# Wider dispatch table rows with zeroed padding, and a smaller blank tile for the table fill

A Trainium2 kernel in raw Bass, reviewed for correctness before it was run.

## The reference

~~~python
import numpy as np
import jax
import jax.numpy as jnp
def _softmax(x, axis=-1):
    return jax.nn.softmax(x, axis=axis)
def _gelu(x):
    return jax.nn.gelu(x, approximate=True)
def _silu(x):
    return jax.nn.silu(x)
def _sigmoid(x):
    return jax.nn.sigmoid(x)
def _layernorm(x, axis=-1, eps=1e-05):
    m = jnp.mean(x, axis=axis, keepdims=True)
    v = jnp.var(x, axis=axis, keepdims=True)
    return (x - m) / jnp.sqrt(v + eps)
def _scatter_add(tgt, idx, src, axis=0):
    return tgt.at[idx].add(src)
def _segment_sum(src, seg, n):
    return jax.ops.segment_sum(src, seg, n)
kernel_name = 'mk_seq_postln_d1_jaxref_r8_d7ed37'
def setup_inputs(seed: int=0):
    np.random.seed(seed)
    _w = jnp.asarray
    def _L0_attn_setup():
        import jax, jax.numpy as jnp
        from jax import lax
        import numpy as np
        D_MODEL = 128
        K = 32
        K_Q = 4
        N_ANCHOR = 4
        N_DECAY = K - N_ANCHOR
        M = 8
        KS = 4
        H = D_MODEL // K
        N_REP = K // K_Q
        DIM_K = D_MODEL
        DIM_DECAY = K
        DIM_Q = K_Q * H * M * 2
        TOTAL = DIM_K + DIM_DECAY + DIM_Q
        B, L = (2, 256)
        key = jax.random.key(seed)
        ks = jax.random.split(key, 8)
        x = jax.random.normal(ks[0], (B, L, D_MODEL), jnp.float32)
        W_in = jax.random.normal(ks[1], (D_MODEL, TOTAL), jnp.float32) * D_MODEL ** (-0.5)
        conv_k = jax.random.normal(ks[2], (KS, 1, DIM_K + DIM_DECAY), jnp.float32) * 0.3
        grid = np.linspace(-np.pi / 3, np.pi / 3, M)
        theta = jnp.asarray(np.tile(grid.reshape(1, 1, 1, 1, M), (1, 1, K, H, 1)), jnp.float32)
        decay_slopes = jnp.log(jnp.exp(jnp.asarray(np.geomspace(0.001, 0.1, N_DECAY), jnp.float32)) - 1.0)
        anchor_slopes = jnp.log(jnp.exp(jnp.asarray(np.geomspace(0.01, 0.1, N_ANCHOR), jnp.float32)) - 1.0)
        score_scale = jnp.ones((K,), jnp.float32)
        lim = float(np.sqrt(6.0 / (H + H)))
        W_re = jax.random.uniform(ks[3], (H, H), jnp.float32, -lim, lim)
        W_im = jax.random.uniform(ks[4], (H, H), jnp.float32, -lim, lim)
        norm_scale = jnp.ones((2 * H,), jnp.float32)
        W_out = jax.random.normal(ks[5], (D_MODEL, D_MODEL), jnp.float32) * D_MODEL ** (-0.5)
        return dict(x=x, W_in=W_in, conv_k=conv_k, theta=theta, decay_slopes=decay_slopes, anchor_slopes=anchor_slopes, score_scale=score_scale, W_re=W_re, W_im=W_im, norm_scale=norm_scale, W_out=W_out)
    _L0_attn_in = _L0_attn_setup()
    def _L0_ffn_setup():
        import jax, jax.numpy as jnp
        import numpy as np
        TOP_K = 2
        def _mlp(x, w_fc, w_proj):
            return jnp.square(jax.nn.relu(x @ w_fc.T)) @ w_proj.T
        key = jax.random.key(seed)
        ks = jax.random.split(key, 6)
        B, S, D, E = (4, 256, 128, 8)
        d_ff = 4 * D
        x = jax.random.normal(ks[0], (B, S, D), dtype=jnp.float32)
        router_w = jax.random.normal(ks[1], (E, D), dtype=jnp.float32) * 0.02
        w_fc = jax.random.normal(ks[2], (E, d_ff, D), dtype=jnp.float32) * 0.02
        w_proj = jax.random.normal(ks[3], (E, D, d_ff), dtype=jnp.float32) * 0.02
        shared_fc = jax.random.normal(ks[4], (d_ff, D), dtype=jnp.float32) * 0.02
        shared_proj = jax.random.normal(ks[5], (D, d_ff), dtype=jnp.float32) * 0.02
        return {'x': x, 'router_w': router_w, 'w_fc': w_fc, 'w_proj': w_proj, 'shared_fc': shared_fc, 'shared_proj': shared_proj}
    _L0_ffn_in = _L0_ffn_setup()
    _d = {'L0_attn_x': _L0_attn_in['x'], 'L0_attn_W_in': _L0_attn_in['W_in'], 'L0_attn_conv_k': _L0_attn_in['conv_k'], 'L0_attn_theta': _L0_attn_in['theta'], 'L0_attn_decay_slopes': _L0_attn_in['decay_slopes'], 'L0_attn_anchor_slopes': _L0_attn_in['anchor_slopes'], 'L0_attn_score_scale': _L0_attn_in['score_scale'], 'L0_attn_W_re': _L0_attn_in['W_re'], 'L0_attn_W_im': _L0_attn_in['W_im'], 'L0_attn_norm_scale': _L0_attn_in['norm_scale'], 'L0_attn_W_out': _L0_attn_in['W_out'], 'L0_ffn_router_w': _L0_ffn_in['router_w'], 'L0_ffn_w_fc': _L0_ffn_in['w_fc'], 'L0_ffn_w_proj': _L0_ffn_in['w_proj'], 'L0_ffn_shared_fc': _L0_ffn_in['shared_fc'], 'L0_ffn_shared_proj': _L0_ffn_in['shared_proj']}
    _x0 = _d['L0_attn_x']
    _d['L0_attn_x'] = jax.random.normal(jax.random.fold_in(jax.random.key(seed), 1), (4, 1024, 128), dtype=_x0.dtype)
    del _x0
    return _d
def reference(L0_attn_x, L0_attn_W_in, L0_attn_conv_k, L0_attn_theta, L0_attn_decay_slopes, L0_attn_anchor_slopes, L0_attn_score_scale, L0_attn_W_re, L0_attn_W_im, L0_attn_norm_scale, L0_attn_W_out, L0_ffn_router_w, L0_ffn_w_fc, L0_ffn_w_proj, L0_ffn_shared_fc, L0_ffn_shared_proj):
    def _L0_attn_ref(x, W_in, conv_k, theta, decay_slopes, anchor_slopes, score_scale, W_re, W_im, norm_scale, W_out):
        import jax, jax.numpy as jnp
        from jax import lax
        import numpy as np
        D_MODEL = 128
        K = 32
        K_Q = 4
        N_ANCHOR = 4
        N_DECAY = K - N_ANCHOR
        M = 8
        KS = 4
        H = D_MODEL // K
        N_REP = K // K_Q
        DIM_K = D_MODEL
        DIM_DECAY = K
        DIM_Q = K_Q * H * M * 2
        TOTAL = DIM_K + DIM_DECAY + DIM_Q
        B, L = (2, 256)
        b, l, _ = x.shape
        z = x @ W_in
        z_mem = z[..., :DIM_K + DIM_DECAY]
        q_raw = z[..., DIM_K + DIM_DECAY:]
        zp = jnp.pad(z_mem, ((0, 0), (KS - 1, 0), (0, 0)))
        z_mem = lax.conv_general_dilated(zp, conv_k, window_strides=(1,), padding='VALID', dimension_numbers=('NWC', 'WIO', 'NWC'), feature_group_count=DIM_K + DIM_DECAY)
        k_val = z_mem[..., :DIM_K].reshape(b, l, K, H)
        s_raw = z_mem[..., -K:].reshape(b, l, K, 1)
        q = q_raw.reshape(b, l, K_Q, H, M, 2)
        q_re, q_im = (q[..., 0], q[..., 1])
        pos = jnp.arange(l, dtype=jnp.float32)
        slopes_d = jax.nn.softplus(decay_slopes).reshape(1, 1, N_DECAY, 1)
        dist = jnp.maximum(jnp.float32(l - 1) - pos, 0.0)
        lw_d = -slopes_d * dist[None, :, None, None]
        slopes_a = jax.nn.softplus(anchor_slopes).reshape(1, 1, N_ANCHOR, 1)
        lw_a = -slopes_a * pos[None, :, None, None]
        log_tw = jnp.concatenate([lw_d, lw_a], axis=2)
        log_p = jnp.clip(score_scale[None, None, :, None] * s_raw, -20.0, 20.0)
        p_w = jnp.exp(log_p + log_tw)
        phi = k_val[..., None] * theta
        re_k = jnp.cos(phi)
        im_k = jnp.sin(phi)
        den = jnp.cumsum(p_w[..., 0], axis=1)
        pwb = p_w[..., None]
        num_re = jnp.cumsum(pwb * re_k, axis=1)
        num_im = jnp.cumsum(pwb * im_k, axis=1)
        inv = lax.rsqrt(jnp.maximum(den, 0.0001))
        inv = (inv * inv)[..., None, None]
        s_re = (num_re * inv).reshape(b, l, K_Q, N_REP, H, M)
        s_im = (num_im * inv).reshape(b, l, K_Q, N_REP, H, M)
        qr = q_re.reshape(b, l, K_Q, 1, H, M)
        qi = q_im.reshape(b, l, K_Q, 1, H, M)
        out_re = jnp.sum(s_re * qr + s_im * qi, axis=-1).reshape(b, l, K, H)
        out_im = jnp.sum(s_im * qr - s_re * qi, axis=-1).reshape(b, l, K, H)
        y_re = out_re * norm_scale[:H] * jnp.diagonal(W_re)
        y_im = out_im * norm_scale[H:] * jnp.diagonal(W_im)
        y = jax.nn.silu((y_re + y_im).reshape(b, l, DIM_K))
        return y @ W_out
    def _L0_ffn_ref(x, router_w, w_fc, w_proj, shared_fc, shared_proj):
        import jax, jax.numpy as jnp
        import numpy as np
        TOP_K = 2
        def _mlp(x, w_fc, w_proj):
            return jnp.square(jax.nn.relu(x @ w_fc.T)) @ w_proj.T
        B, S, D = x.shape
        E = router_w.shape[0]
        T = B * S
        flat = x.reshape(T, D)
        logits = flat @ router_w.T
        probs = jax.nn.softmax(logits.astype(jnp.float32), axis=-1)
        topk_p, topk_i = jax.lax.top_k(probs, TOP_K)
        topk_w = (topk_p / jnp.maximum(topk_p.sum(-1, keepdims=True), 1e-09)).astype(flat.dtype)
        combine = jnp.zeros((T, E), dtype=flat.dtype)
        combine = combine.at[jnp.arange(T)[:, None], topk_i].add(topk_w)
        out = jnp.zeros_like(flat)
        for e in range(E):
            out = out + _mlp(flat, w_fc[e], w_proj[e]) * combine[:, e:e + 1]
        out = out + _mlp(flat, shared_fc, shared_proj)
        return out.reshape(B, S, D)
    x = L0_attn_x
    x = _layernorm(x + _L0_attn_ref(x, L0_attn_W_in, L0_attn_conv_k, L0_attn_theta, L0_attn_decay_slopes, L0_attn_anchor_slopes, L0_attn_score_scale, L0_attn_W_re, L0_attn_W_im, L0_attn_norm_scale, L0_attn_W_out), axis=-1)
    x = _layernorm(x + _L0_ffn_ref(x, L0_ffn_router_w, L0_ffn_w_fc, L0_ffn_w_proj, L0_ffn_shared_fc, L0_ffn_shared_proj), axis=-1)
    return x
_drawn_inputs = setup_inputs
def setup_inputs(seed=0):
    import zlib
    import numpy as np
    out = dict(_drawn_inputs(seed))
    spreads = {'L0_attn_score_scale': (1.0, 0.6), 'L0_attn_norm_scale': (1.0, 0.2)}
    factors = {'L0_attn_anchor_slopes': 35.712,
     'L0_ffn_router_w': 3.247,
     'L0_ffn_w_fc': 3.095,
     'L0_ffn_w_proj': 2.816}
    for name, (base, spread) in spreads.items():
        noise = np.random.default_rng([zlib.crc32(name.encode()), seed]).standard_normal(out[name].shape)
        drawn = base * np.exp(spread * noise) if base else spread * noise
        out[name] = jnp.asarray(drawn.astype(out[name].dtype))
    for name, factor in factors.items():
        out[name] = (out[name] * factor).astype(out[name].dtype)
    return out
~~~

## The kernel before

This version passed the check below.

Parts that the change does not touch are left out, as marked.

~~~python
from collections import namedtuple
from contextlib import ExitStack
import concourse.bass as bass
from concourse import mybir
ALU = mybir.AluOpType
ACT = mybir.ActivationFunctionType
AX = mybir.AxisListType
F32 = mybir.dt.float32
F32R = mybir.dt.float32r
I32 = mybir.dt.int32
U32 = mybir.dt.uint32
P = 128
D = 128
B, L = 4, 1024
TPB = L // P
NT = B * TPB
K, H, M, KQ = 32, 4, 8, 4
REP = K // KQ
KH = K * H
HM = H * M
NF = KH * M
TAPS = 4
HALO = TAPS - 1
E, FF = 8, 512
FC = FF // P
NE = E + 1
GT = 4
BLANK = 4
KG = 64
GK = KH // KG
U = 4
NG = NT // GT
NTOK = B * L
SG = NG // 2
NCONST = 22 + GK * M + KG + TAPS * KH
ROWS = 256
FULL = -(-(2 * NTOK - E * (ROWS - 1)) // ROWS)
HALF = (2 * NTOK - FULL * ROWS + E * (P - 1)) // P
TILES = FULL + HALF
REGION = NTOK
TABLE = E * REGION + E * ROWS
RW = D + 2
XR = 3
NOWHERE = 1 << 20
ROUND = 12582912.0
TURN = 6.283185
HALF_PI = 1.5707963267948966
EPS = 1e-5
WARMING = 5
ROOT_SEED = 0x5F375A00
POWERS = (0, 1, 2, 4, 6)
STEPS = 3
MemoryStage = namedtuple("MemoryStage", "sync background scalar gpsimd tensor vector y_done y_last frac_done k_kept q_kept "
                         "prod_done later_in x_tok_in table_set fills")
DispatchStage = namedtuple("DispatchStage", "sync scalar gpsimd tensor vector sent tabled experts_in")
RoutedStage = namedtuple("RoutedStage", "sync scalar gpsimd tensor vector scattered x_kept rel_done banks kept")
FinishStage = namedtuple("FinishStage", "sync scalar gpsimd tensor vector")
def build(nc, x, x_T, w_mem, w_query, consts, dist, tabs, W_out, router_T, w_up, w_down, out):
    with ExitStack() as c:
        def sb(name, shape, dt=F32):
            return c.enter_context(nc.sbuf_tensor(name, shape, dt))
        x_tok = sb("x_tok", [P, NT, D])
        y_all = sb("y_all", [P, NT, KH])
        ident = sb("ident", [P, P])
        tri = sb("tri", [P, P])
        w_out = sb("w_out", [P, D])
        routerT = sb("routerT", [P, E])
        rows = sb("rows", [P, P + NT])
        w1 = sb("w1", [P, NE, FF])
        w2 = sb("w2", [P, NE, FC, D])
        expert = sb("expert", [1, TILES], I32)
        start = sb("start", [1, TILES], I32)
        eps = sb("eps", [P, 1])
        warm = sb("warm", [P, 1])
        table = nc.dram_tensor("table_scratch", (TABLE, RW), F32, kind="Internal").ap()
        pick_dram = nc.dram_tensor("pick_scratch", (2 * NTOK, D), F32, kind="Internal").ap()
        with ExitStack() as once:
            used_once = Setup(nc, once)
        early = Early(nc, c)
        mem = memory(nc, c, used_once, x_T, w_mem, w_query, consts, dist, tabs, W_out, router_T, x,
                     x_tok, y_all, ident, tri, rows, w_out, routerT, table)
        dis = dispatch(nc, c, early, mem, x_tok, y_all, ident, tri, rows, w_out, routerT, w_up, w_down, w1, w2,
                       expert, start, table)
        rou = routed(nc, c, dis, ident, w1, w2, expert, start, table, pick_dram)
        fin = finish(nc, c, rou, ident, y_all, eps, warm, pick_dram, out)
        block = c.enter_context(nc.Block())
        @block.sync
        def _(sp):
            mem.sync(sp)
            mem.background(sp, dis.sync)
            rou.sync(sp)
            fin.sync(sp)
        @block.scalar
        def _(act):
            tail, rest = dis.scalar(act)
            mem.scalar(act, tail)
            rest()
            rou.scalar(act)
            fin.scalar(act)
        @block.gpsimd
        def _(pool):
            tail, rest = dis.gpsimd(pool)
            mem.gpsimd(pool, tail)
            rest()
            rou.gpsimd(pool)
            fin.gpsimd(pool)
        @block.tensor
        def _(pe):
            tail, rest = dis.tensor(pe)
            mem.tensor(pe, tail)
            rest()
            rou.tensor(pe)
            fin.tensor(pe)
        @block.vector
        def _(dve):
            tail, rest = dis.vector(dve)
            reduce, invert, scale_last = mem.vector(dve, tail)
            rest(reduce, invert, scale_last)
            rou.vector(dve)
            fin.vector(dve)
class Setup:
    def __init__(self, nc, c):
        def sb(name, shape, dt=F32):
            return c.enter_context(nc.sbuf_tensor("setup_" + name, shape, dt))
        QK = KQ * HM
        self.w_in = sb("w_in", [P, KH + K])
        self.wq_raw = sb("wq_raw", [P, 2, QK])
        self.wq_t = sb("wq_t", [P, 2, QK])
        self.consts = sb("consts", [P, NCONST])
        self.theta4 = sb("theta4", [P, GK, M])
        self.dist = sb("dist", [P, L])
        self.lp = sb("lp", [P, L])
# ... lines 133 to 137 left out
class Early:
    def __init__(self, nc, c):
        def sb(name, shape, dt=F32):
            return c.enter_context(nc.sbuf_tensor("dispatch_" + name, shape, dt))
        MOST = REGION // ROWS
        self.xrow = sb("xrow", [P, 2, NT, RW])
        self.x1T = sb("x1T", [P, XR, GT, P])
        self.syT = sb("syT", [P, 2, GT * P])
# ... lines 146 to 179 left out
def memory(nc, outer, once, x_T, w_mem, w_query, consts_d, dist_d, tabs, W_out, router_T, x,
           x_tok, y_all, ident, tri, rows, w_out, routerT, table):
    with ExitStack() as c:
        def sb(name, shape, dt=F32):
            return c.enter_context(nc.sbuf_tensor("memory_" + name, shape, dt))
        def ps(name, shape):
            return c.enter_context(nc.psum_tensor("memory_" + name, shape, F32))
        def sem(name):
            return outer.enter_context(nc.semaphore("memory_" + name))
# ... lines 189 to 191 left out
        QK = KQ * HM
# ... lines 193 to 201 left out
        p_tok = sb("p_tok", [P, TPB, B, K])
        blank = sb("blank", [P, BLANK, RW])
        inv_den = sb("inv_den", [P, TPB, B, K])
        feat = sb("feat", [P, U, 2, NF])
# ... lines 206 to 265 left out
        HL = L // 2
        FILLS = TABLE // (P * BLANK)
        FIRST_FILL = 11
        CHUNKS = ((0, 256), (256, 512), (512, 1024))
        pq_v = pq[:].rearrange("p u c -> p (u c)")
        PART = CHUNKS[0][1]
        PARTS = L // PART
        z_at = [nsum[:, n * 512:n * 512 + HALO + PART] for n in range(PARTS)]
        p_at = (nsum[:, 0:256], pq_v[:, 0:256], pq_v)
        INVERT = {4: 0, 8: 1, 12: 2, 16: 3, 20: 4, 24: 5}
# ... lines 276 to 295 left out
        def background(s, weights):
            s.wait_ge(blanked, 1)
            expert, filled = 0, 0
            for i in range(GT, NT):
# ... lines 300 to 308 left out
                for n in range(filled, due):
                    s.dma_start(table[n * P * BLANK:(n + 1) * P * BLANK, :].rearrange("(p r) c -> p r c", p=P), blank[:]
                                ).then_inc(table_set, 16)
                filled = max(filled, due)
        def scalar(act, tail):
# ... lines 314 to 376 left out
            for i in range(NT):
# ... lines 378 to 392 left out
                if i == 1:
                    exp_p(1)
                    exp_p(2)
                    nc.scalar.activation(warm[:], half_pi[:], ACT.Silu)
        def gpsimd(pool, tail):
            n = [0]
            def link(ins):
                n[0] += 1
                ins.then_inc(pchain, 1)
                pool.wait_ge(pchain, n[0])
            pool.wait_ge(consts_in, 16)
            pool.wait_ge(th_scaled, 1)
            nc.gpsimd.tensor_tensor(th_f[:].rearrange("p g (k m) -> p g k m", m=M),
                                    band.unsqueeze(1).unsqueeze(3).broadcast_to([P, GK, KG, M]),
                                    theta4[:].unsqueeze(2).broadcast_to([P, GK, KG, M]), ALU.mult
                                    ).then_inc(th_made, 1)
            ex, zt, z2, acc = sp[:, 1:2], sp[:, 3:4], sp[:, 4:5], sp[:, 5:6]
            pool.wait_ge(soft_inv, 1)
            link(nc.gpsimd.tensor_tensor(zt, z2, ex, ALU.mult))
            link(nc.gpsimd.tensor_tensor(z2, zt, zt, ALU.mult))
# ... lines 413 to 416 left out
            nc.gpsimd.tensor_scalar(sp[:, 7:8], acc, sp[:, 6:7], -1.0, ALU.add, ALU.mult).then_inc(soft_done, 1)
            pool.wait_ge(coef_done, 1)
            pool.wait_ge(wq_in, 16)
            def by_h(v):
                return v.unsqueeze(1).unsqueeze(3).broadcast_to([P, KQ, H, M])
# ... lines 422 to 429 left out
            def weigh(i):
                j, b = i // B, i % B
                pool.wait_ge(p_kept, 1 if j < 2 else 2 if j < 4 else 3)
                pv = p_tok[:, j, b, :].unsqueeze(2).broadcast_to([P, K, HM])
                for h in range(2):
                    pool.wait_ge(feat_done, 2 * i + 1 + h)
                    v = feat[:, i % U, h].rearrange("p (k c) -> p k c", k=K)
                    nc.gpsimd.tensor_tensor(v, v, pv, ALU.mult).then_inc(wfeat_done, 1)
            def carry(i):
                b = i % B
                pool.wait_ge(wfeat_done, 2 * i + 2)
                pool.wait_ge(rows_kept, 2 * (i - B) + 2)
                nc.gpsimd.sem_inc(carry_due, 1)
                pool.dma_start(feat[0:1, i % U].rearrange("p h c -> p (h c)"), last_rows[32 * b + 31:32 * b + 32, :],
                               accum_op=ALU.add).then_inc(carried[b], 16)
            def scale(j):
                pool.wait_ge(red_done, GT * (j + 1))
                pool.wait_ge(inverted, j + 1)
                nc.gpsimd.tensor_tensor(
                    y_all[:, GT * j:GT * j + GT, :].rearrange("p b (k h) -> p b k h", h=H),
# ... lines 450 to 692 left out
            for i in range(NT):
                j, b = i // B, i % B
                if b % 2 == 0 and 0 < i < NT - 2:
                    q_part(i // 2)
                if i == 0:
                    read_out(0, (0,))
                if i == 2:
                    denominators(0)
                    denominators(1)
                if i + 3 < NT:
                    fraction(i + 3)
                read_out(i, (0, 1) if i else (1,))
                if i in (4, 10):
                    keep_den(i // 10)
                if i < NT - B:
                    reduce(i)
                elif i == NT - B + 1:
                    reduce(i - 1)
                if i == 0:
                    decayed(2)
                if i in INVERT:
                    invert(INVERT[i])
                if i == NT - 4:
                    q_part(NT // 2 - 1)
                tail(i)
            return reduce, invert, scale_last
        return MemoryStage(sync=sync, background=background, scalar=scalar, gpsimd=gpsimd, tensor=tensor, vector=vector,
                           y_done=y_done, y_last=y_last, frac_done=frac_done, k_kept=k_kept, q_kept=q_kept, prod_done=prod_done,
                           later_in=later_in, x_tok_in=x_tok_in, table_set=table_set, fills=FILLS)
def dispatch(nc, outer, early, mem, x_tok, y_all, ident, tri, rows, w_out, routerT, w_up, w_down, w1, w2,
             expert, start, table):
    MOST = REGION // ROWS
    LAST_REDUCES = {0: NT - 3, 1: NT - 2, 2: NT - 1}
    with ExitStack() as c:
        def sb(name, shape, dt=F32):
            return outer.enter_context(nc.sbuf_tensor("dispatch_" + name, shape, dt))
        def ps(name):
            return c.enter_context(nc.psum_tensor("dispatch_" + name, [P, GT * P], F32))
        def sem(name):
            return outer.enter_context(nc.semaphore("dispatch_" + name))
        xrow, x1T, syT, res, stats, mv = early.xrow, early.x1T, early.syT, early.res, early.stats, early.mv
        var, minus_half, root, newton = early.var, early.minus_half, early.root, early.newton
        off, lg, best, which, gap = early.off, early.lg, early.best, early.which, early.gap
        ratio, hot, sel, part, seen, base = early.ratio, early.hot, early.sel, early.part, early.seen, early.base
        hit, spot, slot, steps, fills = early.hit, early.spot, early.slot, early.steps, early.fills
        one8, whole, used, left, halves = early.one8, early.whole, early.used, early.left, early.halves
        stride, base0, past, owner, moved = early.stride, early.base0, early.past, early.owner, early.moved
        bits = early.bits
        ones_r = sb("ones_r", [P, P], F32R)
        tri_r = sb("tri_r", [P, P], F32R)
        srel = sb("srel", [P, 2, GT * P])
        shid = sb("shid", [P, 2, FC, GT * P])
        pa = ps("pa")
        pb = ps("pb")
        sph = [ps(f"sph{i}") for i in range(2)]
        spo = ps("spo")
        ps("unused")
        px = ps("px")
        plr = ps("plr")
        pl, pr = plr[:, 0:GT * E], plr[:, GT * E:2 * GT * E + E]
        shared_in = sem("shared_in")
        experts_in = sem("experts_in")
        chain = sem("chain")
        ones_set = sem("ones_set")
        silu_done = sem("silu_done")
        yT_done = sem("yT_done")
        yT_kept = sem("yT_kept")
        proj_done = sem("proj_done")
        var_done = sem("var_done")
        root_done = sem("root_done")
        x1_done = sem("x1_done")
        row_done = sem("row_done")
        xT_done = sem("xT_done")
        xT_kept = sem("xT_kept")
        log_done = sem("log_done")
        log_kept = sem("log_kept")
        gap_done = sem("gap_done")
        ratio_done = sem("ratio_done")
        sel_done = sem("sel_done")
        seen_done = sem("seen_done")
        rank_done = sem("rank_done")
        slot_done = sem("slot_done")
        weight_done = sem("weight_done")
        total_done = sem("total_done")
        up_done = sem("up_done")
        rel_done = sem("rel_done")
        hid_done = sem("hid_done")
        down_done = sem("down_done")
        added = sem("added")
        sent = [sem(f"sent{r}") for r in range(2)]
        tabled = sem("tabled")
        iota8 = rows[:, 0:E]
        token = rows[:, P:P + NT]
        def group(g):
            return slice(g * GT, (g + 1) * GT)
        def sync(sp, e):
            arrived = shared_in if e == E else experts_in
            sp.dma_start(w1[:, e], w_up[:, e]).then_inc(arrived, 16)
            sp.dma_start(w2[:, e], w_down[:, e]).then_inc(arrived, 16)
        def tensor(pe):
            def turn_y(g):
                pe.wait_ge(silu_done, g + 1)
                if g:
                    pe.wait_ge(yT_kept, g)
                else:
                    pe.wait_ge(mem.frac_done, NT)
                for t in range(GT):
                    last = nc.tensor.transpose(pa[:, t * P:(t + 1) * P], y_all[:, g * GT + t, :], ident[:])
                last.then_inc(yT_done, 1)
            def project(g):
                pe.wait_ge(yT_kept, g + 1)
                if g:
                    pe.wait_ge(var_done, g)
                else:
                    pe.wait_ge(mem.later_in, 48)
                for t in range(GT):
                    last = nc.tensor.matmul(pb[:, t * D:(t + 1) * D], syT[:, g % 2, t * P:(t + 1) * P], w_out[:],
                                            start=True, stop=True)
                last.then_inc(proj_done, 1)
            def turn_x(g):
                pe.wait_ge(x1_done, g + 1)
                if g:
                    pe.wait_ge(xT_kept, g)
                else:
                    pe.wait_ge(mem.k_kept, TPB + 1)
                for t in range(GT):
                    last = nc.tensor.transpose(px[:, t * P:(t + 1) * P], xrow[:, 0, g * GT + t, 0:D], ident[:])
                last.then_inc(xT_done, 1)
            def route(g):
                pe.wait_ge(xT_kept, g + 1)
                if g:
                    pe.wait_ge(slot_done, g)
                else:
                    pe.wait_ge(mem.q_kept, NT // 2)
                for t in range(GT):
                    last = nc.tensor.matmul(pl[:, t * E:(t + 1) * E], x1T[:, g % XR, t, :], routerT[:],
                                            start=True, stop=True)
                last.then_inc(log_done, 1)
            def rank(g):
                pe.wait_ge(sel_done, g + 1)
                pe.wait_ge(seen_done, g + 1)
                pe.wait_ge(log_kept, g + 1)
                sv = sel[:, g % 2].rearrange("p t e -> p (t e)")
                nc.tensor.matmul(pr[:, 0:GT * E], tri_r[:], sv, start=True, stop=False)
                for t in range(GT - 1):
                    nc.tensor.matmul(pr[:, (t + 1) * E:GT * E], ones_r[:],
                                     sel[:, g % 2, t:t + 1, :].broadcast_to([P, GT - 1 - t, E]), start=False, stop=False)
                nc.tensor.matmul(pr[:, 0:GT * E], ones_r[:],
                                 seen[:, g % 2].unsqueeze(1).broadcast_to([P, GT, E]), start=False, stop=True
                                 ).then_inc(rank_done, 1)
            def total():
                pe.wait_ge(seen_done, NG + 1)
                pe.wait_ge(slot_done, NG)
                nc.tensor.matmul(pr[:, GT * E:], ones_r[:], seen[:, NG % 2], start=True, stop=True).then_inc(total_done, 1)
            def up(g, q):
                n = g * FC + q
                if n >= 2:
                    pe.wait_ge(rel_done, n - 1)
                if n == 0:
                    pe.wait_ge(shared_in, 32)
                    pe.wait_ge(mem.prod_done, 2 * NT)
                nc.tensor.matmul(sph[q % 2][:], w1[:, E, q * P:(q + 1) * P],
                                 x1T[:, g % XR].rearrange("p t c -> p (t c)"), start=True, stop=True
                                 ).then_inc(up_done, 1)
            def down(g, t):
                if t == 0:
                    pe.wait_ge(hid_done, g * FC + FC)
                    if g:
                        pe.wait_ge(added, g)
                for q in range(FC):
                    last = nc.tensor.matmul(spo[:, t * D:(t + 1) * D], shid[:, g % 2, q, t * P:(t + 1) * P],
                                            w2[:, E, q, :], start=(q == 0), stop=(q == FC - 1))
                if t == GT - 1:
                    last.then_inc(down_done, 1)
            def tail(i):
                if i == NT - 4:
                    turn_y(0)
                    project(0)
                elif i == NT - 3:
                    turn_y(1)
                elif i == NT - 2:
# ... lines 874 to 918 left out
        def scalar(act):
# ... lines 920 to 923 left out
                    act.wait_ge(mem.y_last, g - (TPB - 2) + 1)
                v = y_all[:, group(g), :]
                nc.scalar.activation(v, v, ACT.Silu).then_inc(silu_done, 1)
            def keep_y(g):
                act.wait_ge(yT_done, g + 1)
                if g >= 2:
                    act.wait_ge(proj_done, g - 1)
                nc.scalar.copy(syT[:, g % 2], pa[:]).then_inc(yT_kept, 1)
            def second_row(g):
                act.wait_ge(x1_done, g + 1)
                nc.scalar.copy(xrow[:, 1, group(g), 0:D], xrow[:, 0, group(g), 0:D]).then_inc(row_done, 1)
            def keep_x(g):
                act.wait_ge(xT_done, g + 1)
                if g >= XR:
                    act.wait_ge(up_done, (g - XR + 1) * FC)
                nc.scalar.copy(x1T[:, g % XR].rearrange("p t c -> p (t c)"), px[:]).then_inc(xT_kept, 1)
            def slope(g):
                act.wait_ge(gap_done, g + 1)
                nc.scalar.activation(ratio[:], gap[:], ACT.Tanh, scale=0.5).then_inc(ratio_done, 1)
            def weigh(g):
                act.wait_ge(ratio_done, g + 1)
                nc.scalar.activation(xrow[:, 0, group(g), D + 1], ratio[:], ACT.Copy, scale=0.5, bias=0.5)
                nc.scalar.activation(xrow[:, 1, group(g), D + 1], ratio[:], ACT.Copy, scale=-0.5, bias=0.5
                                     ).then_inc(weight_done, 1)
            def relu(g, q):
                n = g * FC + q
                act.wait_ge(up_done, n + 1)
                if n >= 2:
                    act.wait_ge(hid_done, n - 1)
                nc.scalar.activation(srel[:, q % 2, :], sph[q % 2][:], ACT.Relu).then_inc(rel_done, 1)
            def square(g, q):
                act.wait_ge(rel_done, g * FC + q + 1)
                if g >= 2:
                    act.wait_ge(down_done, g - 1)
                nc.scalar.activation(shid[:, g % 2, q, :], srel[:, q % 2, :], ACT.Square).then_inc(hid_done, 1)
            def tail(i):
                if i in (12, 20):
                    silu(i // 8 - 1)
                if i == NT - 4:
                    keep_y(0)
                if i == NT - 3:
                    for g in range(2, NG - 2):
                        silu(g)
                    nc.scalar.copy(tri_r[:], tri[:])
                    nc.scalar.activation(ones_r[:], tri[:], ACT.Copy, bias=1.0, scale=0.0).then_inc(ones_set, 1)
                    keep_y(1)
            def rest():
                keep_x(0)
                second_row(0)
                slope(0)
                weigh(0)
                keep_y(2)
                for g in range(NG):
                    if 0 < g < NG - 1:
                        keep_x(g + 1)
                    relu(g, 0)
                    square(g, 0)
                    if 0 < g < NG - 1:
                        second_row(g + 1)
                    relu(g, 1)
                    if g == 0:
                        keep_x(1)
                    square(g, 1)
                    if g == 0:
                        second_row(1)
                    if 0 < g < NG - 1:
                        slope(g + 1)
                        weigh(g + 1)
                    relu(g, 2)
                    square(g, 2)
                    if g == 0:
                        slope(1)
                        weigh(1)
                    relu(g, 3)
                    square(g, 3)
                    if g in (2, 3):
                        silu(g + 4)
                    if g + 3 < NG:
                        keep_y(g + 3)
            return tail, rest
        def gpsimd(pool):
            def inverse_root(g):
                pool.wait_ge(var_done, g + 1)
                nc.gpsimd.tensor_tensor(root[:], var[:], minus_half[:], ALU.pow).then_inc(root_done, 1)
            def scatter(g):
                pool.wait_ge(row_done, g + 1)
                pool.wait_ge(weight_done, g + 1)
                pool.wait_ge(slot_done, g + 1)
                if g == 0:
                    pool.wait_ge(mem.table_set, 16 * mem.fills)
                for t in range(GT):
                    if t == 2 and g + 2 in POWERS:
                        inverse_root(g + 2)
                    n = g * GT + t
                    for r in range(2):
                        if g < NG - 1 and (g - 1) * FC + t + 3 > 0:
                            pool.wait_ge(hid_done if r else up_done, (g - 1) * FC + t + 3)
                        nc.gpsimd.indirect_dma_start(
                            out=table, in_=xrow[:, r, n, :], in_offset=None,
                            out_offset=bass.IndirectOffsetOnAxis(ap=slot[:, r, n:n + 1], axis=0)
                        ).then_inc(sent[r], 16)
            def tail(i):
                if i >= NT - 2:
                    inverse_root(i - (NT - 2))
            def rest():
                for g in range(NG):
                    scatter(g)
            return tail, rest
        def vector(dve):
            cnt = [0]
            def link(ins):
                cnt[0] += 1
                ins.then_inc(chain, 1)
                dve.wait_ge(chain, cnt[0])
            def constants():
                dve.wait_ge(mem.later_in, 48)
                nc.vector.memset(minus_half[:], -0.5)
                nc.vector.tensor_scalar(seen[:].rearrange("p s e -> p (s e)"), rows[:, 0:2 * E], 0.0, None, ALU.mult
                                        ).then_inc(seen_done, 1)
                nc.vector.tensor_scalar(off[:], iota8, float(REGION), -1.0, ALU.mult, ALU.add)
                nc.vector.tensor_scalar(steps[:, 0], rows[:, 0:MOST], float(ROWS), float(ROWS), ALU.mult, ALU.add)
                nc.vector.tensor_scalar(steps[:, 1], rows[:, 0:MOST], float(P), None, ALU.mult)
                nc.vector.memset(one8[:], 1.0)
                link(nc.vector.memset(used[:], 0.0))
            def tokens():
                for r in range(2):
                    last = nc.vector.tensor_scalar(xrow[:, r, :, D:D + 1].bitcast(U32), token.unsqueeze(2),
                                                   float(r * NTOK), None, ALU.add)
                link(last)
            def residual(g):
                dve.wait_ge(proj_done, g + 1)
                if g:
                    dve.wait_ge(x1_done, g)
                else:
                    dve.wait_ge(mem.x_tok_in, 16 * B)
                link(nc.vector.tensor_tensor(res[:].rearrange("p t c -> p (t c)"), pb[:],
                                             x_tok[:, group(g), :].rearrange("p t c -> p (t c)"), ALU.add))
                for t in range(GT):
                    last = nc.vector.bn_stats(stats[:, t, :], res[:, t, :])
                link(last)
                for t in range(GT):
                    last = nc.vector.bn_aggr(mv[:, t, :], stats[:, t, :])
                link(last)
                nc.vector.tensor_scalar(var[:], mv[:, :, 1], EPS, None, ALU.add).then_inc(var_done, 1)
            def normalise(g):
                dve.wait_ge(var_done, g + 1)
                if g in POWERS:
                    dve.wait_ge(root_done, POWERS.index(g) + 1)
                else:
                    link(nc.vector.tensor_scalar(bits[:], var[:].bitcast(I32), 1, None, ALU.logical_shift_right))
                    link(nc.vector.tensor_scalar(root[:].bitcast(I32), bits[:], -1.0, float(ROOT_SEED), ALU.mult, ALU.add))
                for n in range(1 if g in POWERS else STEPS):
                    link(nc.vector.tensor_tensor(newton[:, 0], var[:], root[:], ALU.mult))
                    link(nc.vector.scalar_tensor_tensor(newton[:, 1], newton[:, 0], -0.5, root[:], ALU.mult, ALU.mult))
                    link(nc.vector.scalar_tensor_tensor(root[:], newton[:, 1], 1.5, root[:], ALU.add, ALU.mult))
                for t in range(GT):
                    last = nc.vector.tensor_scalar(xrow[:, 0, g * GT + t, 0:D], res[:, t, :], mv[:, t, 0:1],
                                                   root[:, t:t + 1], ALU.subtract, ALU.mult)
                last.then_inc(x1_done, 1)
            def choose(g):
                dve.wait_ge(log_done, g + 1)
                nc.vector.tensor_copy(lg[:].rearrange("p t e -> p (t e)"), pl).then_inc(log_kept, 1)
                dve.wait_ge(log_kept, g + 1)
                for t in range(GT):
                    last = nc.vector.max(best[:, t, :], lg[:, t, :])
                link(last)
                nc.vector.tensor_tensor(gap[:], best[:, :, 0], best[:, :, 1], ALU.subtract).then_inc(gap_done, 1)
                for t in range(GT):
                    last = nc.vector.max_index(which[:, t, :], best[:, t, :], lg[:, t, :])
                link(last)
                hv = hot[:, g % 2]
                link(nc.vector.tensor_tensor(hv, iota8.unsqueeze(1).unsqueeze(1).broadcast_to([P, 2, GT, E]),
                                             which[:, :, 0:2].rearrange("p t r -> p r t").unsqueeze(3)
                                             .broadcast_to([P, 2, GT, E]), ALU.is_equal))
                nc.vector.tensor_tensor(sel[:, g % 2], hv[:, 0], hv[:, 1], ALU.add).then_inc(sel_done, 1)
            def count(g):
                dve.wait_ge(sel_done, g + 1)
                link(nc.vector.tensor_reduce(part[:], sel[:, g % 2].bitcast(F32).rearrange("p t e -> p e t"), AX.X,
                                             ALU.add))
                nc.vector.tensor_tensor(seen[:, (g + 1) % 2], seen[:, g % 2].bitcast(F32), part[:], ALU.add
                                        ).then_inc(seen_done, 1)
            def place(g):
                dve.wait_ge(rank_done, g + 1)
                link(nc.vector.tensor_tensor(base[:], pr[:, 0:GT * E].rearrange("p (t e) -> p t e", e=E),
                                             off[:].unsqueeze(1).broadcast_to([P, GT, E]), ALU.add))
                link(nc.vector.tensor_tensor(hit[:], base[:].unsqueeze(1).broadcast_to([P, 2, GT, E]), hot[:, g % 2],
                                             ALU.mult))
                link(nc.vector.tensor_reduce(spot[:], hit[:], AX.X, ALU.add))
                nc.vector.tensor_copy(slot[:, :, group(g)], spot[:]).then_inc(slot_done, 1)
            def add_shared(g):
                dve.wait_ge(down_done, g + 1)
                nc.vector.tensor_tensor(y_all[:, group(g), :], spo[:].rearrange("p (t c) -> p t c", c=D),
                                        xrow[:, 0, group(g), 0:D], ALU.add).then_inc(added, 1)
            def table_of_tiles():
                dve.wait_ge(total_done, 1)
# ... lines 1119 to 1203 left out
def routed(nc, outer, dis, ident, w1, w2, expert, start, table, pick_dram):
    HALVES = ROWS // P
    U = 4
    XU = 8
    with ExitStack() as c:
        def sb(name, shape, dt=F32):
            return c.enter_context(nc.sbuf_tensor("routed_" + name, shape, dt))
        def ps(name, shape):
            return c.enter_context(nc.psum_tensor("routed_" + name, shape, F32))
        def sem(name):
            return outer.enter_context(nc.semaphore("routed_" + name))
        xg = sb("xg", [P, XU, HALVES, RW])
        xs = sb("xs", [P, 2, ROWS])
        w1c = sb("w1c", [P, U, FF])
# ... lines 1218 to 1249 left out
        def sync(sp):
# ... lines 1251 to 1263 left out
            tiles(lambda: None, load)
        def gpsimd(pool):
            def body(t, u):
                pool.wait_ge(kept, t + 1)
                for h in range(height(t)):
                    nc.gpsimd.indirect_dma_start(
# ... lines 1270 to 1382 left out
def finish(nc, outer, rou, ident, y_all, eps, warm, pick_dram, out):
    with ExitStack() as c:
        def sb(name, shape, dt=F32):
            return c.enter_context(nc.sbuf_tensor("finish_" + name, shape, dt))
        def sem(name):
            return outer.enter_context(nc.semaphore("finish_" + name))
        AS_THEY_COME = 2
        PARTS = [(g, range(GT)) for g in range(NG - 1)] + [(NG - 1, range(0, 2)), (NG - 1, range(2, GT))]
        BY_DVE = (NG,)
        BY_POOL = (3, 4, 5, 6)
# ... lines 1393 to 1399 left out
        both = [c.enter_context(nc.psum_tensor(f"finish_both{g}", [P, GT * D], F32)) for g in range(NG)]
# ... lines 1401 to 1467 left out
        def scalar(act):
# ... lines 1469 to 1492 left out
            normalise(NG - 1, (0, 1))
        def gpsimd(pool):
            for n, g in enumerate(BY_POOL):
                pool.wait_ge(picked[g], 32)
                v = slice(g * GT, (g + 1) * GT)
                nc.gpsimd.tensor_tensor(pick[:, 0, v, :], pick[:, 0, v, :], pick[:, 1, v, :], ALU.add).then_inc(pooled, 1)
# ... lines 1499 to 1536 left out
def kernel(**inputs):
# ... lines 1538 to 1548 left out
    consts[:, 0] = np.tile(np.concatenate([flat("decay_slopes"), flat("anchor_slopes")]), B)
    consts[:, 1] = np.tile(flat("score_scale"), B)
    consts[:, 2:6] = np.tile(conv[:, KH:KH + K].T, (B, 1))
# ... lines 1552 to 1554 left out
    consts[:, 22:38] = np.tile(flat("theta").reshape(GK, KG, M).transpose(1, 0, 2).reshape(KG, GK * M), (2, 1))
    consts[:, 38:102] = np.tile(np.eye(KG), (2, 1))
# ... lines 1557 to 1579 left out
    args = [nc.dram_tensor(n, a.shape, mb.dt.float32, kind="ExternalInput").ap() for n, a in arrays.items()]
    out = nc.dram_tensor("out", (B, L, D), mb.dt.float32, kind="ExternalOutput").ap()
# ... lines 1582 to 1585 left out
~~~

## The change

The rows of the dispatch table grow from 130 to 144 floats, so each is 576 bytes, a whole number of 64-byte blocks, for the scatter and the later gather. The new columns of `xrow` are zeroed once by GpSimd early in the memory stage, and the first scatter waits for that through a new semaphore `padded`. `BLANK` drops from 4 to 2 to give back on-chip space, so the table is blanked with twice as many, smaller DMAs.

~~~diff
--- before.py
+++ after.py
@@ -24,9 +24,9 @@
 E, FF = 8, 512
 FC = FF // P
 NE = E + 1
 GT = 4
-BLANK = 4
+BLANK = 2
 KG = 64
 GK = KH // KG
 U = 4
 NG = NT // GT
@@ -38,9 +38,9 @@
 HALF = (2 * NTOK - FULL * ROWS + E * (P - 1)) // P
 TILES = FULL + HALF
 REGION = NTOK
 TABLE = E * REGION + E * ROWS
-RW = D + 2
+RW = D + 16
 XR = 3
 NOWHERE = 1 << 20
 ROUND = 12582912.0
 TURN = 6.283185
@@ -779,8 +779,9 @@
         hid_done = sem("hid_done")
         down_done = sem("down_done")
         added = sem("added")
         sent = [sem(f"sent{r}") for r in range(2)]
+        padded = sem("padded")
         tabled = sem("tabled")
         iota8 = rows[:, 0:E]
         token = rows[:, P:P + NT]
         def group(g):
@@ -1010,8 +1011,9 @@
                 pool.wait_ge(weight_done, g + 1)
                 pool.wait_ge(slot_done, g + 1)
                 if g == 0:
                     pool.wait_ge(mem.table_set, 16 * mem.fills)
+                    pool.wait_ge(padded, 1)
                 for t in range(GT):
                     if t == 2 and g + 2 in POWERS:
                         inverse_root(g + 2)
                     n = g * GT + t
@@ -1022,8 +1024,10 @@
                             out=table, in_=xrow[:, r, n, :], in_offset=None,
                             out_offset=bass.IndirectOffsetOnAxis(ap=slot[:, r, n:n + 1], axis=0)
                         ).then_inc(sent[r], 16)
             def tail(i):
+                if i == 0:
+                    nc.gpsimd.memset(xrow[:, :, :, D + 2:RW], 0.0).then_inc(padded, 1)
                 if i >= NT - 2:
                     inverse_root(i - (NT - 2))
             def rest():
                 for g in range(NG):
~~~

## The check

The check is the build for the chip, then a run in the instruction-level simulator with its race detector on. The run must end, and the outputs must be finite and agree with the reference within bounds. The ways it can end:

A. it passes
B. a data race: two accesses to the same memory (SBUF, PSUM or DRAM) that nothing orders, a PSUM bank conflict among them
C. a semaphore race: a wait that different increments can meet, or an increment or clear that is not ordered with a wait and can change what the wait sees
D. deadlock or hang: instructions wait on each other for ever, whether the build finds the cycle, the simulator stops, or the run times out
E. NaN or inf turns up in an output or on the way
F. wrong values: finite, but they differ from the reference by more than the check allows
G. a read of memory that was never written or still holds another tile's data, or an access out of bounds
H. the build refuses the kernel: no space, an operand or instruction that the hardware rules do not allow, or a check of the builder such as low-precision accumulation
I. the chip stops the program with an error

## The review, before the run

**Where `xrow` lives (least trusted).** `build` opens `with ExitStack() as once: used_once = Setup(nc, once)`, leaves that block, and then runs `early = Early(nc, c)`. The space of the Setup tensors is released before Early allocates, so `xrow`, Early's first tensor, starts where Setup started. Setup is still live at run time, because `memory(...)` receives `used_once`.

Setup's visible layout in bytes per partition:
- `w_in` 0–640
- `wq_raw` to 1664
- `wq_t` to 2688
- `consts` (614 floats) to 5144
- `theta4` to about 5208
- `dist` to about 9304
- `lp` to about 13400

`xrow` is now 2·32·576 = 36864 bytes and covers all of these. The memset of `xrow[:, :, :, D + 2:RW]` writes bytes 520–575 of every 576-byte row:
- Row 9 hits 5704–5759, inside `dist`.
- Row 18 hits 10888–10943, about `lp` elements 396–409, in chunk (256, 512).
- Row 19 hits about elements 540–553, in chunk (512, 1024).

Small alignment padding would not move the pads out of these tensors.

**When the memset runs.** It sits in GpSimd's `tail` under `if i == 0`, with no wait of its own. By then GpSimd has waited for `soft_inv`, `coef_done`, `wq_in`, `p_kept >= 1` and the first `feat_done` values. In the vector loop, `decayed(2)` runs at the end of trip 0, after `read_out(0, (1,))`. That read-out consumes the features `weigh(0)` has just produced. ScalarE issues `exp_p(1)` and `exp_p(2)` only at `i == 1`.

By their names and chunks, these steps read `dist` and write and read `lp`; their bodies are not shown. GpSimd first asks for `p_kept` 2 at j = 2 and 3 at j = 4 (`1 if j < 2 else 2 if j < 4 else 3`). Nothing visible makes the memset wait for them. `padded` orders only the memset before the scatter, not earlier Setup users before the memset.

The older writers of `xrow` (`normalise`, the copies, the scatter's producers) belong to the dispatch stage, near the end of the memory loop or after it. The memset moves the first write of this space to the start. If it lands first, it also zeroes `dist` or log weights.

**Padding inside the dispatch stage: safe.** The pad columns are disjoint from `0:D`, `D` and `D+1`. The scatter reads whole rows after `pool.wait_ge(padded, 1)`, one increment against one wait. Later scatters follow in program order.

**Blank fill.** TABLE = 8·4096 + 8·256 = 34816 rows. `FILLS` goes from 68 to 136, and 136·256 = 34816 exactly, so no row is left out. The wait is `16 * mem.fills` = 2176. The `due` formula is not shown. A fixed number of fills per trip would fall short and hang, but 68 over 21 trips is not a whole number, so it probably scales with `FILLS`. The memset of `blank` is not shown either; it must cover `RW` columns, or the table holds unwritten bytes.

**Space.** `xrow` grows by 3584 bytes and `blank` shrinks by 928, about +2.6 KB at the memory-stage peak. `xg` grows by 896 bytes, in the routed stage. The Trainium skill's SBUF page gives about 208 KiB usable per partition. The visible permanent tensors, Early and the visible memory tensors leave room, but the hidden allocations could use it up.

**Shapes and indices.** The table, `blank`, `xrow` and `xg` all take `RW`. Row-index scatter still addresses whole rows, and the token and weight columns keep their places. PSUM use and numerics do not change.

The suspicion that stays open is the unordered GpSimd write over Setup's storage. Two engines touch the same bytes without a semaphore chain, so the race detector should report it before any comparison of values.

Chances: A 0.09, B 0.74, C 0.01, D 0.03, E 0.01, F 0.03, G 0.03, H 0.05, I 0.01

Forecast: B

## The result

The version failed with a data race.

~~~text
RaceCondition: Single-core race (core 0)
WRITE(dispatch_xrow) without proper synchronization with prior op READ(setup_wq_t) which is Pool instruction #23, but this WRITE is only synchronized with Pool instructions through #22.
Prior Instruction I-2363 :  PL TensorTensor wait:S[memory_pchain]>=12 out=[dt.float32@memory_wq_set:[[256, 128], [1, 256]]] in=[dt.float32@memory_wq_set:[[256, 128], [1, 256]], dt.float32@setup_wq_t_set:[[256, 128], [1, 256]]] op=AluOpType.add  update:S[memory_wq_made]++1
Current Instruction I-2369 :  PL Memset out=[dt.float32@dispatch_xrow_set+130:[[9216, 128], [144, 64], [1, 14]]] mode=Const constant=0  update:S[dispatch_padded]++1
~~~

## The repair

A later version passed the same check. Against the failing version:

~~~diff
--- before.py
+++ after.py
@@ -1019,22 +1019,22 @@
                     n = g * GT + t
                     for r in range(2):
                         if g < NG - 1 and (g - 1) * FC + t + 3 > 0:
                             pool.wait_ge(hid_done if r else up_done, (g - 1) * FC + t + 3)
                         nc.gpsimd.indirect_dma_start(
                             out=table, in_=xrow[:, r, n, :], in_offset=None,
                             out_offset=bass.IndirectOffsetOnAxis(ap=slot[:, r, n:n + 1], axis=0)
                         ).then_inc(sent[r], 16)
             def tail(i):
-                if i == 0:
-                    nc.gpsimd.memset(xrow[:, :, :, D + 2:RW], 0.0).then_inc(padded, 1)
                 if i >= NT - 2:
                     inverse_root(i - (NT - 2))
+                if i == NT - 1:
+                    nc.gpsimd.memset(xrow[:, :, :, D + 2:RW], 0.0).then_inc(padded, 1)
             def rest():
                 for g in range(NG):
                     scatter(g)
             return tail, rest
         def vector(dve):
             cnt = [0]
             def link(ins):
                 cnt[0] += 1
                 ins.then_inc(chain, 1)
~~~

## Why

**Shared storage.** `build` allocates the Setup tensors inside `with ExitStack() as once: used_once = Setup(nc, once)` and closes that stack. It then runs `early = Early(nc, c)`, so Early's tensors reuse Setup's addresses. The Setup tensors stay in use while the memory stage runs. Every writer of an Early tensor therefore has to come after the last use of the Setup bytes beneath it.

**The overlap.** The offsets below assume that `xrow` starts where Setup starts and that the first tensors have no gaps between them.
- `w_in` is 160 floats and takes bytes 0–639. `wq_raw` takes 640–1663 and `wq_t` takes 1664–2687.
- A row of `xrow` is now 144 floats, or 576 bytes. The new columns `D + 2:RW` are bytes 520–575 of each row.
- Row 2 starts at 1152, so its padding is 1672–1727. Row 3's padding is 2248–2303. Both lie inside `wq_t`.

The message agrees. The memset writes at offset 130 with step 144, 64 rows and 14 columns. The earlier read covers all 256 floats of `setup_wq_t`.

**The missing order.** The change added this to GpSimd's `tail`:
`if i == 0: nc.gpsimd.memset(xrow[:, :, :, D + 2:RW], 0.0).then_inc(padded, 1)`.

No wait stands in front of it. The earlier Pool instruction is the TensorTensor add that reads `wq_t`. It waits on `memory_pchain` and increments `memory_wq_made`.

That increment goes to `wq_made`, not to Pool's own chain. The waits Pool meets before the memset carry it only through Pool instruction #22, and the add is #23. Program order on Pool is not accepted as completion, so the checker reports a write after an unordered read.

**Why the parent passed.** It had no such memset. The `xrow` writers shown there belong to the dispatch stage. `normalise`, `second_row` and `weigh` wait on its semaphores; `tokens` has no wait in its body, and its call is in lines left out. The new memset put a write to this space into the first trip of the memory loop.

**The repair.** One change matters: the condition goes from `i == 0` to `i == NT - 1`, and the memset now follows `inverse_root(i - (NT - 2))`. At that trip the call is `inverse_root(1)`, which executes `pool.wait_ge(var_done, g + 1)`, that is, 2.

`var_done` is raised by the Vector engine at the end of `residual(g)`, after PE's `proj_done`. By then the query weights should long have been consumed. Earlier waits in the loop, such as `red_done` in `scale`, point the same way. The exact link from `wq_made` into these chains is in lines left out, so it is inferred from the names and from the repair's pass.

This is a cure. As far as the race detector shows, the write really moves behind the last use of the Setup bytes it covers. The first scatter still waits for `padded`, and `rest()` issues the scatters after the tail in program order. Placing the memset after `inverse_root` within the same trip adds the newest wait. Whether the other order would also pass was not run.

The repair leaves `BLANK = 2`, `RW = D + 16`, the fills and the `padded` wait alone. These were not at fault, since the repaired version passes with them.

**Not settled.** The checker stopped at its first finding. The memset also covered bytes of `consts`, `dist` and `lp`. Whether any of their users were still unordered at trip 0 is not shown. A wait on `wq_made` before the early memset would address the reported pair, but perhaps not those tensors (not run).

## On a chip

The reported pair would probably do no harm. Both instructions run on GpSimd over all 128 partitions, and the Trainium skill's GPSIMD page says each core serves its own 16 partitions and starts the next instruction only after its share of the last, so each core would read `wq_t` before zeroing it. If users of `dist` or `lp` on other engines were also still to come, the memset could corrupt live data, but nothing shown establishes that.

## The review in hindsight

The forecast was right. The deciding step was noticing that `once` closes before `Early(nc, c)`, so `xrow` lies on Setup's bytes, and that the memset "sits in GpSimd's `tail` under `if i == 0`, with no wait of its own."

The victim was a different one. The review worked out the padding of rows 9, 18 and 19 against `dist` and `lp`, but skipped rows 2 and 3, which its own layout places inside `wq_t`. It then concluded that "Two engines touch the same bytes without a semaphore chain". The tool's pair is GpSimd against itself.

The list of waits GpSimd had passed, `wq_in` among them, covers other producers. It was not asked whether Pool had waited for its own earlier reads. The `link` helper in the memory stage's `gpsimd`, which waits on `pchain` after each increment, shows that this kernel does not treat Pool program order as completion.

## What to carry to other kernels

When a change adds an early write to a tensor, find out whose storage lies beneath it, especially where a scope is closed before the tensors inside it are last used. Map the exact bytes written, strided columns included, onto every older tensor, and require a wait that covers each one's last read and last write. Include accesses on the writing engine itself: the race detector here did not take program order on GpSimd as completion. Moving an initialisation later, behind waits that already exist, can be the simplest cure.
